# AdaLN block with gated causal scan and top-2 expert feed-forward

A Trainium2 kernel in Tile, and a series of changes to it. Each change is traced through the code, then its result is given.

`front` walks 16 blocks of four 128-token tiles through layer norm, the gated scan, a second norm and the router; `experts` loads and scales the expert weights beside it. Every eight token tiles, `dispatch` scatters 2048 rows from the Pool queue into per-expert slots in DRAM, and `list_tiles` works out on the chip which blocks of 128 slots to process, leaving their row offsets and expert numbers in `trow`. `moe_step` pipelines those tiles: `moe_load` reads a slot block by a register offset, the matrix products run on fp16 halves and then fp32, and `moe_down` scatters results to `y` by row number. `combine` reads `y` back, applies the gates and the residual, and stores the output. The framework orders instructions by their tile and DRAM accesses, and `no_dep` excuses pairs that touch different rows of one DRAM tensor.

## The reference

~~~python
import numpy as np
import jax
import jax.numpy as jnp
def _softmax(x, axis=-1):
    return jax.nn.softmax(x, axis=axis)
def _gelu(x):
    return jax.nn.gelu(x, approximate=True)
def _silu(x):
    return jax.nn.silu(x)
def _sigmoid(x):
    return jax.nn.sigmoid(x)
def _layernorm(x, axis=-1, eps=1e-05):
    m = jnp.mean(x, axis=axis, keepdims=True)
    v = jnp.var(x, axis=axis, keepdims=True)
    return (x - m) / jnp.sqrt(v + eps)
def _scatter_add(tgt, idx, src, axis=0):
    return tgt.at[idx].add(src)
def _segment_sum(src, seg, n):
    return jax.ops.segment_sum(src, seg, n)
kernel_name = 'mk_adaln_d1_jaxref_r8_be4a76'
def setup_inputs(seed: int=0):
    np.random.seed(seed)
    _w = jnp.asarray
    def _L0_attn_setup():
        import jax, jax.numpy as jnp
        import numpy as np
        def _prefix_scan_causal(x, a):
            def combine(c1, c2):
                a1, x1 = c1
                a2, x2 = c2
                return (a2 * a1, a2 * x1 + x2)
            _, h = jax.lax.associative_scan(combine, (a, x), axis=1)
            return h
        key = jax.random.key(seed)
        ks = jax.random.split(key, 4)
        B, S, D = (8, 512, 128)
        scale = 1.0 / np.sqrt(D)
        x = jax.random.normal(ks[0], (B, S, D), dtype=jnp.float32)
        Wg = jax.random.normal(ks[1], (D, D), dtype=jnp.float32) * scale
        Wv = jax.random.normal(ks[2], (D, D), dtype=jnp.float32) * scale
        Wd = jax.random.normal(ks[3], (D, D), dtype=jnp.float32) * scale
        bg = jnp.zeros((D,), jnp.float32)
        bv = jnp.zeros((D,), jnp.float32)
        bd = jnp.full((D,), 1.0, jnp.float32)
        return {'x': x, 'Wg': Wg, 'bg': bg, 'Wv': Wv, 'bv': bv, 'Wd': Wd, 'bd': bd}
    _L0_attn_in = _L0_attn_setup()
    def _L0_ffn_setup():
        import jax, jax.numpy as jnp
        import numpy as np
        D, H, O, E, TOPK = (128, 512, 128, 8, 2)
        B, L = (2, 256)
        ROUTE_SCALE = 1.0
        key = jax.random.key(seed)
        ks = jax.random.split(key, 7)
        gb = float(np.sqrt(6.0 / (E + D)))
        return {'x': jax.random.normal(ks[0], (B, L, D), dtype=jnp.float32), 'gate_w': jax.random.uniform(ks[1], (E, D), jnp.float32, -gb, gb), 'gate_b': jnp.zeros((E,), jnp.float32), 'w1': jax.random.normal(ks[2], (E, D, H), jnp.float32) * 0.02, 'b1': jnp.zeros((E, H), jnp.float32), 'w2': jax.random.normal(ks[3], (E, H, O), jnp.float32) * 0.02, 'b2': jnp.zeros((E, O), jnp.float32)}
    _L0_ffn_in = _L0_ffn_setup()
    _L0_c = _w((lambda *s: np.random.randn(*s).astype(np.float32) * 0.05)(32, 128))
    _L0_wmod = _w((lambda *s: np.random.randn(*s).astype(np.float32) * 0.05)(128, 6 * 128) * 128 ** (-0.5))
    _d = {'L0_attn_x': _L0_attn_in['x'], 'L0_attn_Wg': _L0_attn_in['Wg'], 'L0_attn_bg': _L0_attn_in['bg'], 'L0_attn_Wv': _L0_attn_in['Wv'], 'L0_attn_bv': _L0_attn_in['bv'], 'L0_attn_Wd': _L0_attn_in['Wd'], 'L0_attn_bd': _L0_attn_in['bd'], 'L0_ffn_gate_w': _L0_ffn_in['gate_w'], 'L0_ffn_gate_b': _L0_ffn_in['gate_b'], 'L0_ffn_w1': _L0_ffn_in['w1'], 'L0_ffn_b1': _L0_ffn_in['b1'], 'L0_ffn_w2': _L0_ffn_in['w2'], 'L0_ffn_b2': _L0_ffn_in['b2'], 'L0_c': _L0_c, 'L0_wmod': _L0_wmod}
    _x0 = _d['L0_attn_x']
    _d['L0_attn_x'] = jax.random.normal(jax.random.fold_in(jax.random.key(seed), 1), (32, 256, 128), dtype=_x0.dtype)
    del _x0
    return _d
def reference(L0_attn_x, L0_attn_Wg, L0_attn_bg, L0_attn_Wv, L0_attn_bv, L0_attn_Wd, L0_attn_bd, L0_ffn_gate_w, L0_ffn_gate_b, L0_ffn_w1, L0_ffn_b1, L0_ffn_w2, L0_ffn_b2, L0_c, L0_wmod):
    def _L0_attn_ref(x, Wg, bg, Wv, bv, Wd, bd):
        import jax, jax.numpy as jnp
        import numpy as np
        def _prefix_scan_causal(x, a):
            def combine(c1, c2):
                a1, x1 = c1
                a2, x2 = c2
                return (a2 * a1, a2 * x1 + x2)
            _, h = jax.lax.associative_scan(combine, (a, x), axis=1)
            return h
        g = jax.nn.sigmoid(jnp.einsum('bsd,ed->bse', x, Wg) + bg)
        a = jax.nn.sigmoid(jnp.einsum('bsd,ed->bse', x, Wd) + bd)
        v = jnp.einsum('bsd,ed->bse', x, Wv) + bv
        h = _prefix_scan_causal((1.0 - a) * v, a)
        return h * g
    def _L0_ffn_ref(x, gate_w, gate_b, w1, b1, w2, b2):
        import jax, jax.numpy as jnp
        import numpy as np
        D, H, O, E, TOPK = (128, 512, 128, 8, 2)
        B, L = (2, 256)
        ROUTE_SCALE = 1.0
        Bb, Ll, Dd = x.shape
        N = Bb * Ll
        x_flat = x.reshape(N, Dd)
        logits = x_flat @ gate_w.T + gate_b
        probs = jax.nn.softmax(logits * ROUTE_SCALE, axis=-1)
        topk_vals, topk_idx = jax.lax.top_k(probs, TOPK)
        dense_gate = jnp.zeros((N, E), probs.dtype).at[jnp.arange(N)[:, None], topk_idx].set(topk_vals)
        h = jax.nn.relu(jnp.einsum('nd,edh->neh', x_flat, w1) + b1)
        y = jnp.einsum('neh,eho->neo', h, w2) + b2
        out_flat = jnp.einsum('ne,neo->no', dense_gate, y)
        return out_flat.reshape(Bb, Ll, O)
    x = L0_attn_x
    mod = (_silu(L0_c) @ L0_wmod).reshape(L0_c.shape[0], 6, 1, -1)
    sa, ca, ga, sb, cb, gb = (mod[:, 0], mod[:, 1], mod[:, 2], mod[:, 3], mod[:, 4], mod[:, 5])
    ga = (2 * (ga >= 0) - 1) * jnp.maximum(jnp.abs(ga), 0.25)
    gb = (2 * (gb >= 0) - 1) * jnp.maximum(jnp.abs(gb), 0.25)
    h = _layernorm(x, axis=-1) * (1 + ca) + sa
    x = x + ga * _L0_attn_ref(h, L0_attn_Wg, L0_attn_bg, L0_attn_Wv, L0_attn_bv, L0_attn_Wd, L0_attn_bd)
    h = _layernorm(x, axis=-1) * (1 + cb) + sb
    x = x + gb * _L0_ffn_ref(h, L0_ffn_gate_w, L0_ffn_gate_b, L0_ffn_w1, L0_ffn_b1, L0_ffn_w2, L0_ffn_b2)
    return x
_drawn_inputs = setup_inputs
def setup_inputs(seed=0):
    import zlib
    import numpy as np
    out = dict(_drawn_inputs(seed))
    spreads = {'L0_attn_bg': (0.0, 0.8),
     'L0_attn_bv': (0.0, 0.632),
     'L0_attn_bd': (1.0, 0.6),
     'L0_ffn_gate_b': (0.0, 0.8),
     'L0_ffn_b1': (0.0, 0.8),
     'L0_ffn_b2': (0.0, 0.612)}
    factors = {'L0_ffn_gate_w': 3.684, 'L0_ffn_w1': 6.886, 'L0_ffn_w2': 5.409}
    for name, (base, spread) in spreads.items():
        noise = np.random.default_rng([zlib.crc32(name.encode()), seed]).standard_normal(out[name].shape)
        drawn = base * np.exp(spread * noise) if base else spread * noise
        out[name] = jnp.asarray(drawn.astype(out[name].dtype))
    for name, factor in factors.items():
        out[name] = (out[name] * factor).astype(out[name].dtype)
    return out
~~~

## The kernel

This version passes the check below.

~~~python
from contextlib import ExitStack
import concourse.bass as bass
import concourse.tile as tile
from concourse import mybir
from concourse.masks import make_identity
from concourse._compat import with_exitstack
F32 = mybir.dt.float32
F16 = mybir.dt.float16
BF16 = mybir.dt.bfloat16
I32 = mybir.dt.int32
AF = mybir.ActivationFunctionType
ALU = mybir.AluOpType
AX = mybir.AxisListType
PSUM = bass.MemoryType.PSUM
DRAM = bass.MemoryType.DRAM
ENG = mybir.EngineType
P = 128
E = 8
HID = 512
NCH = HID // P
NB_S = 32
SEQ = 256
NTOK = NB_S * SEQ
NTILE = NTOK // P
EPS = 1e-5
ROW = 132
TPB = 4
RT = 8
EPOCHS = (48, 16)
LEAD = 4
WPK = HID + NCH
NWB = 4
WHY = "worked out on the chip within these bounds"
@with_exitstack
def adaln_block_kernel(ctx, tc, x, wgT, bg, wvT, bv, wdT, bd, gwT, gateb, w1, b1, w2, b2, cT, wmod, out):
    nc = tc.nc
    def pool(name, bufs, **kw):
        return ctx.enter_context(tc.tile_pool(name=name, bufs=bufs, **kw))
    cpool = pool("cpool", 1)
    sm = pool("sm", 2)
    wk = pool("wk", 2)
    rows_p = pool("rows", 2)
    mo = pool("mo", 3)
    dr = pool("dr", 1, space=DRAM)
    ps1 = pool("ps1", 4, space=PSUM)
    ps_h = pool("ps_h", 2, space=PSUM)
    ps_x = pool("ps_x", 1, space=PSUM)
    ps_y = pool("ps_y", 1, space=PSUM)
    def const(shape, dt, name):
        return cpool.tile(shape, dt, tag=name, name=name)
    xts = {}
    def p1_load(blk):
        xts[blk] = wk.tile([P, TPB, P], F32, tag="xt", name="xt", bufs=4)
        nc.sync.dma_start(
            xts[blk], x[blk * TPB * P : (blk + 1) * TPB * P, :].rearrange("(t p) d -> p t d", p=P)
        )
    p1_load(0)
    cts = const([P, NB_S], F32, "cts")
    nc.scalar.dma_start(cts, cT)
    wms = const([P, 6 * P], F32, "wms")
    nc.scalar.dma_start(wms, wmod)
    p1_load(1)
    wq = {}
    for n, src in (("d", wdT), ("v", wvT), ("g", wgT)):
        wq[n] = const([P, P], F32, f"w{n}")
        nc.scalar.dma_start(wq[n], src)
    bq = {}
    for n, src in (("g", bg), ("v", bv), ("d", bd)):
        bq[n] = const([P, 1], F32, f"b{n}")
        nc.sync.dma_start(bq[n], src)
    gws = const([P, E], F32, "gws")
    nc.sync.dma_start(gws, gwT)
    gbias = const([P, E], F32, "gbias")
    nc.sync.dma_start(gbias, gateb.partition_broadcast(P))
    w2s = const([P, E, NCH, P], F32, "w2s")
    b2s = const([P, E, P], F32, "b2s")
    ident = const([P, P], F32, "ident")
    make_identity(nc, ident)
    trim = const([P, P], BF16, "trim")
    nc.gpsimd.memset(trim, 0.0)
    nc.gpsimd.affine_select(
        out=trim, in_=trim, pattern=[[1, P]], compare_op=ALU.is_gt, fill=-1.0, base=0, channel_multiplier=-1
    )
    ones = const([P, P], BF16, "ones")
    nc.gpsimd.memset(ones, 1.0)
    smask = const([P, E, RT], F32, "smask")
    nc.gpsimd.memset(smask, 1.0)
    nc.gpsimd.memset(smask[:, :, 0:1], 0.0)
    ecol_i = const([P, E], I32, "ecol_i")
    nc.gpsimd.iota(ecol_i, pattern=[[1, E]], base=0, channel_multiplier=0)
    ecol = const([P, E], F32, "ecol")
    nc.gpsimd.tensor_copy(ecol, ecol_i)
    desc = const([P, E], F32, "desc")
    nc.gpsimd.tensor_scalar(desc, ecol, -1.0, float(E), ALU.mult, ALU.add)
    pcol_i = const([P, 1], I32, "pcol_i")
    nc.gpsimd.iota(pcol_i, pattern=[[0, 1]], base=0, channel_multiplier=1)
    pcol = const([P, 1], F32, "pcol")
    nc.gpsimd.tensor_copy(pcol, pcol_i)
    pcol128 = const([P, 1], F32, "pcol128")
    nc.gpsimd.tensor_scalar(pcol128, pcol, float(P), None, ALU.mult)
    sig = const([P, NB_S], F32, "sig")
    nc.scalar.activation(sig, cts, AF.Sigmoid)
    sc = const([P, NB_S], F32, "sc")
    nc.vector.tensor_tensor(sc, cts, sig, ALU.mult)
    pm = ps1.tile([P, 512], F32, tag="ps1", name="pm")
    for j in range(6):
        nc.tensor.matmul(
            pm[:, j * NB_S : (j + 1) * NB_S], wms[:, j * P : (j + 1) * P], sc, start=True, stop=True
        )
    md = const([P, 6, NB_S], F32, "md")
    nc.vector.tensor_copy(md.rearrange("p a b -> p (a b)"), pm[:, : 6 * NB_S])
    sa, ga_r, sb, gb_r = (md[:, i, :] for i in (0, 2, 3, 5))
    ca1 = const([P, NB_S], F32, "ca1")
    nc.vector.tensor_scalar(ca1, md[:, 1, :], 1.0, None, ALU.add)
    bq["nd"] = const([P, 1], F32, "bnd")
    nc.vector.tensor_scalar(bq["nd"], bq["d"], -1.0, None, ALU.mult)
    def clamped(src, name):
        sg = const([P, NB_S], F32, name + "_s")
        nc.vector.tensor_scalar(sg, src, 0.0, 2.0, ALU.is_ge, ALU.mult)
        mag = const([P, NB_S], F32, name + "_m")
        nc.vector.scalar_tensor_tensor(mag, src, -1.0, src, ALU.mult, ALU.max)
        nc.vector.tensor_scalar(mag, mag, 0.25, None, ALU.max)
        o = const([P, NB_S], F32, name)
        nc.vector.scalar_tensor_tensor(o, sg, -1.0, mag, ALU.add, ALU.mult)
        return o
    ga = clamped(ga_r, "ga")
    def pow2(m, name):
        pt = ps1.tile([P, 512], F32, tag="ps1", name="pt")
        nc.tensor.transpose(pt[:1, :P], m, ident)
        o = const([1, 1], F32, name + "_o")
        nc.vector.tensor_reduce(o, pt[:1, :P], AX.X, ALU.max)
        nc.vector.tensor_scalar(o, o, 2.0**-30, 2.0**60, ALU.max, ALU.min)
        ud = const([1, 2], I32, name + "_ud")
        nc.vector.tensor_scalar(ud[:, 1:2], o.bitcast(I32), 0x7F800000, None, ALU.bitwise_and)
        nc.vector.tensor_scalar(ud[:, 0:1], ud[:, 1:2], -1.0, float(268 << 23), ALU.mult, ALU.add)
        nc.vector.tensor_scalar(ud[:, 1:2], ud[:, 1:2], float(-(14 << 23)), None, ALU.add)
        pb = ps1.tile([P, 512], F32, tag="ps1", name="pb")
        one = const([1, P], F32, name + "_1")
        nc.vector.memset(one, 1.0)
        nc.tensor.matmul(pb[:, :2], one, ud.bitcast(F32), start=True, stop=True)
        r = const([P, 2], F32, name + "_r")
        nc.vector.tensor_copy(r, pb[:, :2])
        return r
    cb1 = const([P, NB_S], F32, "cb1")
    nc.vector.tensor_scalar(cb1, md[:, 4, :], 1.0, None, ALU.add)
    xb = const([P, 4], F32, "xb")
    nc.vector.tensor_reduce(xb[:, 0:1], cb1, AX.X, ALU.max, apply_absolute_value=True)
    nc.vector.tensor_reduce(xb[:, 1:2], sb, AX.X, ALU.max, apply_absolute_value=True)
    nc.vector.scalar_tensor_tensor(xb[:, 2:3], xb[:, 0:1], 11.4, xb[:, 1:2], ALU.mult, ALU.add)
    sx = pow2(xb[:, 2:3], "sx")
    cbs = const([P, NB_S], F32, "cbs")
    nc.vector.tensor_scalar(cbs, cb1, sx[:, 0:1], None, ALU.mult)
    sbs = const([P, NB_S], F32, "sbs")
    nc.vector.tensor_scalar(sbs, sb, sx[:, 0:1], None, ALU.mult)
    gwi = const([P, P + E], F32, "gwi")
    nc.vector.tensor_copy(gwi[:, :P], ident)
    nc.vector.tensor_scalar(gwi[:, P:], gws, sx[:, 1:2], None, ALU.mult)
    x1 = const([P, NTILE, P], F32, "x1")
    gates = const([P, NTILE, 2], F32, "gates")
    gbb = const([P, NB_S, P], F32, "gbb")
    w1f = gbb.rearrange("p b d -> p (b d)").rearrange("p (e h) -> p e h", e=E)
    w1p = const([P, E, WPK], F32, "w1p")
    w1h = w1p[:, :, :HID].bitcast(F16)[:, :, :HID]
    w1l = w1p[:, :, :HID].bitcast(F16)[:, :, HID:]
    b1s = w1p[:, :, HID:]
    wbuf = [const([P, WPK], F32, f"wbuf{i}") for i in range(NWB)]
    def experts():
        for e in range(E):
            nc.sync.dma_start(w1f[:, e, :], w1[e])
            yield
        nc.scalar.dma_start(b1s, b1)
        nc.scalar.dma_start(b2s.rearrange("p e d -> p (e d)"), b2.partition_broadcast(P))
        wm = const([P, E + 1], F32, "wm")
        for e in range(E):
            nc.scalar.dma_start(w2s[:, e], w2[:, e])
            nc.vector.tensor_reduce(wm[:, e : e + 1], w1f[:, e, :], AX.X, ALU.max, apply_absolute_value=True)
            yield
        nc.vector.tensor_reduce(wm[:, E:], wm[:, :E], AX.X, ALU.max)
        sw = pow2(wm[:, E:], "sw")
        both = const([P, 2], F32, "both")
        nc.vector.tensor_tensor(both, sx, sw, ALU.mult)
        yield
        nc.vector.tensor_scalar(b1s, b1s, both[:, 0:1], None, ALU.mult)
        for e in range(E):
            nc.scalar.activation(w1h[:, e, :], w1f[:, e, :], AF.Copy, scale=sw[:, 0:1])
            nc.vector.scalar_tensor_tensor(
                w1l[:, e, :], w1f[:, e, :], sw[:, 0:1], w1h[:, e, :], ALU.mult, ALU.subtract
            )
            nc.vector.tensor_scalar(w2s[:, e], w2s[:, e], both[:, 1:2], None, ALU.mult)
            yield
        gbt = clamped(gb_r, "gbt")
        pg = ps1.tile([P, 512], F32, tag="ps1", name="pg")
        nc.tensor.transpose(pg[:NB_S, :P], gbt, ident)
        gbrow = const([NB_S, P], F32, "gbrow")
        nc.vector.tensor_copy(gbrow, pg[:NB_S, :P])
        gb_d = dr.tile([NB_S, P], F32, name="gb_d")
        nc.scalar.dma_start(gb_d, gbrow)
        nc.scalar.dma_start(
            gbb.rearrange("p b d -> p (b d)"), gb_d.rearrange("b d -> (b d)").partition_broadcast(P)
        )
        yield
    def stats(src, tag):
        n = TPB
        st = sm.tile([P, n, 6], F32, tag=tag + "st", name=tag + "st")
        for t in range(n):
            nc.vector.bn_stats(st[:, t, :], src[:, t, :])
        def new(nm, dt=F32):
            return sm.tile([P, n], dt, tag=tag + nm, name=tag + nm)
        mean, v, t, y = new("m"), new("v"), new("t"), new("y")
        yi = new("yi", I32)
        nc.vector.tensor_tensor(t, st[:, :, 1], st[:, :, 4], ALU.subtract)
        nc.vector.scalar_tensor_tensor(t, t, 0.25, t, ALU.mult, ALU.mult)
        nc.vector.scalar_tensor_tensor(v, st[:, :, 2], EPS * P, st[:, :, 5], ALU.add, ALU.add)
        nc.vector.scalar_tensor_tensor(v, v, 1.0 / P, t, ALU.mult, ALU.add)
        nc.vector.tensor_tensor(mean, st[:, :, 1], st[:, :, 4], ALU.add)
        nc.vector.tensor_scalar(mean, mean, 0.5, None, ALU.mult)
        nc.vector.tensor_scalar(yi, v.bitcast(I32), 1, None, ALU.arith_shift_right)
        nc.vector.tensor_scalar(y.bitcast(I32), yi, -1.0, float(0x5F3759DF), ALU.mult, ALU.add)
        for _ in range(3):
            nc.vector.tensor_tensor(t, y, y, ALU.mult)
            nc.vector.scalar_tensor_tensor(t, t, -0.5, v, ALU.mult, ALU.mult)
            nc.vector.scalar_tensor_tensor(y, t, 1.5, y, ALU.add, ALU.mult)
        return mean, y
    def normed(src, mr, tag):
        xn = wk.tile([P, TPB, P], F32, tag=tag, name=tag)
        for t in range(TPB):
            nc.vector.tensor_scalar(
                xn[:, t, :], src[:, t, :], mr[0][:, t : t + 1], mr[1][:, t : t + 1], ALU.subtract, ALU.mult
            )
        return xn
    def to_channels(xn, b0, mul, add, tag):
        pt = ps1.tile([P, 512], F32, tag="ps1", name="pt")
        for t in range(TPB):
            nc.tensor.transpose(pt[:, t * P : (t + 1) * P], xn[:, t, :], ident)
        o = wk.tile([P, TPB * P], F32, tag=tag, name=tag)
        for b in range(2):
            s = slice(b * SEQ, (b + 1) * SEQ)
            nc.scalar.activation(
                o[:, s],
                pt[:, s],
                AF.Identity,
                bias=add[:, b0 + b : b0 + b + 1],
                scale=mul[:, b0 + b : b0 + b + 1],
            )
        return o
    def p1_attn(B):
        b0, xt = B["b0"], xts[B["blk"]]
        mr = stats(xt, "a")
        yield
        xn = normed(xt, mr, "xn")
        yield
        hT = to_channels(xn, b0, ca1, sa, "hT")
        yield
        z = {}
        for n in ("d", "v", "g"):
            z[n] = ps1.tile([P, 512], F32, tag="ps1", name="z" + n)
            nc.tensor.matmul(z[n], wq[n], hT, start=True, stop=True)
        oma = wk.tile([P, 512], F32, tag="oma", name="oma")
        nc.scalar.activation(oma, z["d"], AF.Sigmoid, bias=bq["nd"], scale=-1.0)
        a = B["a"] = wk.tile([P, 512], F32, tag="a", name="a")
        nc.scalar.activation(a, z["d"], AF.Sigmoid, bias=bq["d"])
        vi = B["vi"] = wk.tile([P, 512], F32, tag="vi", name="vi")
        nc.vector.scalar_tensor_tensor(vi, z["v"], bq["v"], oma, ALU.add, ALU.mult)
        g = B["g"] = wk.tile([P, 512], F32, tag="g", name="g")
        nc.scalar.activation(g, z["g"], AF.Sigmoid, bias=bq["g"])
        yield
    def p1_scan(B):
        b0, t0 = B["b0"], B["t0"]
        h = wk.tile([P, 512], F32, tag="h", name="h")
        hg = wk.tile([P, 512], F32, tag="hg", name="hg")
        pb = ps1.tile([P, 512], F32, tag="ps1", name="pb")
        for b in range(2):
            s = slice(b * SEQ, (b + 1) * SEQ)
            nc.vector.tensor_tensor_scan(h[:, s], B["a"][:, s], B["vi"][:, s], 0.0, ALU.mult, ALU.add)
            nc.vector.scalar_tensor_tensor(
                hg[:, s], h[:, s], ga[:, b0 + b : b0 + b + 1], B["g"][:, s], ALU.mult, ALU.mult
            )
            for t in (2 * b, 2 * b + 1):
                nc.tensor.transpose(pb[:, t * P : (t + 1) * P], hg[:, t * P : (t + 1) * P], ident)
        yield
        xo = x1[:, t0 : t0 + TPB, :]
        nc.vector.tensor_tensor(
            xo.rearrange("p t d -> p (t d)"), pb, xts.pop(B["blk"]).rearrange("p t d -> p (t d)"), ALU.add
        )
        yield
        mr = stats(xo, "b")
        yield
        B["xn"] = normed(xo, mr, "xn2")
        yield
    def p1_rows(B, rows, lg):
        r0 = B["r0"]
        h2 = to_channels(B["xn"], B["b0"], cbs, sbs, "h2")
        yield
        for t in range(0, TPB, 2):
            pr = ps1.tile([P, 512], F32, tag="ps1", name="pr")
            prv = pr[:, : 2 * (P + E)].rearrange("p (t f) -> p t f", t=2)
            for u in range(2):
                nc.tensor.matmul(
                    prv[:, u, :], h2[:, (t + u) * P : (t + u + 1) * P], gwi, start=True, stop=True
                )
            nc.vector.tensor_tensor(
                lg[:, r0 + t : r0 + t + 2, :],
                prv[:, :, P:],
                gbias.unsqueeze(1).to_broadcast([P, 2, E]),
                ALU.add,
            )
            nc.scalar.copy(rows[:, r0 + t : r0 + t + 2, 0, :P], prv[:, :, :P])
            nc.vector.tensor_copy(
                rows[:, r0 + t : r0 + t + 2, 1, :P], rows[:, r0 + t : r0 + t + 2, 0, :P]
            )
            yield
    def pick(pr, oh, m, n):
        nc.vector.tensor_reduce(m, pr, AX.X, ALU.max)
        q = sm.tile([P, n, E], F32, tag="pq", name="pq")
        nc.vector.tensor_tensor(q, pr, m.unsqueeze(2).to_broadcast([P, n, E]), ALU.is_equal)
        nc.vector.tensor_tensor(q, q, desc.unsqueeze(1).to_broadcast([P, n, E]), ALU.mult)
        mq = sm.tile([P, n], F32, tag="pmq", name="pmq")
        nc.vector.tensor_reduce(mq, q, AX.X, ALU.max)
        nc.vector.tensor_tensor(oh, q, mq.unsqueeze(2).to_broadcast([P, n, E]), ALU.is_equal)
    def route(G, lg, t0):
        n = RT
        bc = lambda a: a.unsqueeze(2).to_broadcast([P, n, E])
        m = sm.tile([P, n], F32, tag="rm", name="rm")
        nc.vector.tensor_reduce(m, lg, AX.X, ALU.max)
        pr = sm.tile([P, n, E], F32, tag="pr", name="pr")
        nc.vector.tensor_tensor(pr, lg, bc(m), ALU.subtract)
        nc.scalar.activation(pr, pr, AF.Exp)
        s = sm.tile([P, n], F32, tag="rs", name="rs")
        nc.vector.tensor_reduce(s, pr, AX.X, ALU.add)
        nc.vector.reciprocal(s, s)
        nc.vector.tensor_tensor(pr, pr, bc(s), ALU.mult)
        oh = sm.tile([P, 2, n, E], F32, tag="oh", name="oh")
        pick(pr, oh[:, 0], gates[:, t0 : t0 + n, 0], n)
        nc.vector.scalar_tensor_tensor(pr, oh[:, 0], -2.0, pr, ALU.mult, ALU.add)
        pick(pr, oh[:, 1], gates[:, t0 : t0 + n, 1], n)
        ohb = sm.tile([P, E, n], BF16, tag="ohb", name="ohb")
        nc.vector.tensor_tensor(ohb.rearrange("p e t -> p t e"), oh[:, 0], oh[:, 1], ALU.add)
        ohf = ohb.rearrange("p e t -> p (e t)")
        pk = ps1.tile([P, 512], F32, tag="ps1", name="pk")
        nc.tensor.matmul(pk[:, : E * n], ones, ohf, start=True, stop=True)
        nc.tensor.matmul(pk[:, E * n : 2 * E * n], trim, ohf, start=True, stop=True)
        inc = sm.tile([P, E, n], F32, tag="inc", name="inc")
        nc.vector.tensor_tensor_scan(
            inc.rearrange("p e t -> p (e t)"),
            smask.rearrange("p e t -> p (e t)"),
            pk[:, : E * n],
            0.0,
            ALU.mult,
            ALU.add,
        )
        pos = sm.tile([P, E, n], F32, tag="pos", name="pos")
        nc.vector.tensor_tensor(pos, inc, G["base"].unsqueeze(2).to_broadcast([P, E, n]), ALU.add)
        nc.vector.tensor_tensor(
            pos.rearrange("p e t -> p (e t)"),
            pk[:, E * n : 2 * E * n],
            pos.rearrange("p e t -> p (e t)"),
            ALU.add,
        )
        nbase = sm.tile([P, E], F32, tag="base", name="base", bufs=3)
        nc.vector.tensor_tensor(nbase, G["base"], inc[:, :, n - 1], ALU.add)
        G["base"] = nbase
        for c in range(2):
            nc.vector.tensor_tensor(oh[:, c], oh[:, c], pos.rearrange("p e t -> p t e"), ALU.mult)
        idx = rows_p.tile([P, 2, n], I32, tag="idx", name="idx")
        idf = sm.tile([P, 2, n], F32, tag="idf", name="idf")
        nc.vector.tensor_reduce(idf, oh, AX.X, ALU.add)
        nc.vector.tensor_copy(idx, idf)
        return idx
    def no_dep(a, others, why):
        for b in others:
            tc.declare_no_dep(a, b, reason=why)
    def dispatch(G, k, rows, lg):
        idx = route(G, lg, G["t0"] + k * RT)
        for t in range(RT):
            for c in range(2):
                i = nc.gpsimd.indirect_dma_start(
                    out=G["slots"][:, :],
                    out_offset=bass.IndirectOffsetOnAxis(ap=idx[:, c, t : t + 1], axis=0),
                    in_=rows[:, t, c, :],
                    in_offset=None,
                ).ins
                no_dep(i, G["scatters"], "each slot is written once")
                no_dep(i, G["reads"], "the tiles read so far are of earlier slots")
                G["scatters"].append(i)
    def open_epoch(gi):
        tg = EPOCHS[gi]
        cap = tg * P + P
        G = {"t0": sum(EPOCHS[:gi]), "tg": tg, "cap": cap, "scatters": [], "reads": [], "backs": [], "n": 0}
        G["slots"] = dr.tile([E * cap + P, ROW], F32, name=f"slots{gi}")
        G["y"] = dr.tile([2 * tg * P, P], F32, name=f"y{gi}")
        ecap = G["ecap"] = const([P, E], F32, f"ecap{gi}")
        nc.gpsimd.tensor_scalar(ecap, ecol, float(cap), None, ALU.mult)
        ecapj = G["ecapj"] = const([P, E], F32, f"ecapj{gi}")
        nc.gpsimd.tensor_scalar(ecapj, ecap, pcol128, None, ALU.add)
        G["base"] = ecap
        done = G["done"] = sm.tile([P, E], F32, tag="done", name="done")
        nc.gpsimd.memset(done, 0.0)
        zr = G["zr"] = const([P, ROW], F32, f"zr{gi}")
        nc.gpsimd.memset(zr, 0.0)
        nc.gpsimd.iota(zr[:, P:].bitcast(I32), pattern=[[0, ROW - P]], base=2 * tg * P, channel_multiplier=1)
        ids = G["ids"] = const([P, tg, 2], I32, f"ids{gi}")
        nc.gpsimd.iota(ids, pattern=[[2 * P, tg], [1, 2]], base=0, channel_multiplier=2)
        return G
    def list_tiles(G, k):
        last = (k + 1) * RT == G["tg"]
        upto = 2 * G["tg"] + E - 1 if last else max(0, 2 * RT * (k + 1) - (E - 1))
        K = upto - G["n"]
        G["n"] = upto
        cap = float(G["cap"])
        def new(nm, w=E, dt=F32):
            return sm.tile([P, w], dt, tag="l" + nm, name="l" + nm)
        nt, ni, end, start, ge, sel = new("nt"), new("ni", E, I32), new("end"), new("st"), new("ge"), new("se")
        if last:
            pi = sm.tile([1, E], I32, tag="pi", name="pi")
            nc.vector.tensor_copy(pi, G["base"][0:1, :])
            for e in range(E):
                if e % 4 == 0:
                    _, at = nc.values_load_multi_w_load_instructions(
                        pi[0:1, e : e + 4],
                        engines=[ENG.SP],
                        min_val=0,
                        max_val=E * G["cap"],
                        skip_runtime_bounds_check_because=WHY,
                    )
                i = nc.sync.dma_start(G["slots"][bass.ds(at[e % 4], P), :], G["zr"]).ins
                no_dep(i, G["scatters"], "each slot is written once")
                no_dep(i, G["reads"], "the tiles read so far are of earlier slots")
                G["scatters"].append(i)
            i = nc.sync.dma_start(G["slots"][E * G["cap"] :, :], G["zr"]).ins
            no_dep(i, G["scatters"], "the last slots are no expert's")
            no_dep(i, G["reads"], "the tiles read so far are of earlier slots")
            G["scatters"].append(i)
        nc.vector.scalar_tensor_tensor(nt, G["base"], float(P - 1 if last else 0), G["ecap"], ALU.add, ALU.subtract)
        nc.vector.tensor_copy(ni, nt)
        nc.vector.tensor_scalar(ni, ni, 7, None, ALU.arith_shift_right)
        nc.vector.tensor_copy(nt, ni)
        nc.vector.tensor_tensor(nt, nt, G["done"], ALU.subtract)
        nc.vector.tensor_tensor_scan(end, smask[:, 0, 1:2].to_broadcast([P, E]), nt, 0.0, ALU.mult, ALU.add)
        nc.vector.tensor_tensor(start, end, nt, ALU.subtract)
        nc.vector.tensor_scalar(ge, end, pcol, None, ALU.is_le)
        nc.vector.scalar_tensor_tensor(sel, start, pcol, ge, ALU.is_le, ALU.subtract)
        tl = new("tl", 2)
        nc.vector.tensor_reduce(tl[:, 1:2], ge, AX.X, ALU.add)
        nc.vector.tensor_tensor(end, G["done"], start, ALU.subtract)
        nc.vector.scalar_tensor_tensor(end, end, float(P), G["ecapj"], ALU.mult, ALU.add)
        nc.vector.tensor_tensor(end, end, sel, ALU.mult)
        nc.vector.tensor_reduce(tl[:, 0:1], end, AX.X, ALU.add)
        if last:
            none = new("no", 1)
            nc.vector.tensor_scalar(none, tl[:, 1:2], float(E), None, ALU.is_ge)
            nc.vector.scalar_tensor_tensor(tl[:, 0:1], none, E * cap, tl[:, 0:1], ALU.mult, ALU.add)
        else:
            nc.vector.tensor_scalar(start, start, -1.0, float(K), ALU.mult, ALU.add)
            nc.vector.scalar_tensor_tensor(start, start, 0.0, nt, ALU.max, ALU.min)
            done = sm.tile([P, E], F32, tag="done", name="done")
            nc.vector.tensor_tensor(done, G["done"], start, ALU.add)
            G["done"] = done
        nc.vector.tensor_scalar(tl[:, 1:2], tl[:, 1:2], float(E - 1), None, ALU.min)
        pt = ps1.tile([P, 512], F32, tag="ps1", name="ptl")
        for f in range(2):
            nc.tensor.matmul(pt[:1, f * P : (f + 1) * P], tl[:, f : f + 1], ident, start=True, stop=True)
        trow = rows_p.tile([1, 2 * P], I32, tag="trow", name="trow", bufs=3)
        nc.vector.tensor_copy(trow, pt[:1, : 2 * P])
        n0 = len(G["scatters"])
        for j in range(K):
            tiles.append({"G": G, "j": j, "trow": trow, "seen": n0})
    tiles = []
    at = {"load": 0, "weights": 0, "turn": 0, "up": 0, "down": 0}
    regs = {}
    def moe_load(T):
        G, j, trow = T["G"], T["j"], T["trow"]
        if j % 4 == 0:
            kw = dict(min_val=0, skip_runtime_bounds_check_because=WHY)
            _, regs["row"] = nc.values_load_multi_w_load_instructions(
                trow[0:1, j : j + 4], engines=[ENG.SP], max_val=E * G["cap"], **kw
            )
            _, regs["e"] = nc.values_load_multi_w_load_instructions(
                trow[0:1, P + j : P + j + 4], engines=[ENG.SP, ENG.PE, ENG.DVE], max_val=E - 1, **kw
            )
        T["e"] = regs["e"][j % 4]
        xs = T["xs"] = mo.tile([P, ROW], F32, tag="xs", name="xs", bufs=LEAD + 3)
        i = nc.sync.dma_start(xs, G["slots"][bass.ds(regs["row"][j % 4], P), :]).ins
        no_dep(i, G["scatters"][T["seen"] :], "slots of later tiles")
        G["reads"].append(i)
    def moe_weights(T):
        wb = T["wb"] = wbuf[at["weights"] % NWB]
        nc.sync.dma_start(wb.unsqueeze(1), w1p[:, bass.ds(T["e"], 1), :])
    def moe_turn(T):
        px = ps_x.tile([P, 512], F32, tag="px", name="px")
        nc.tensor.transpose(px[:, :P], T["xs"][:, :P], ident)
        xh = T["xh"] = mo.tile([P, P], F16, tag="xh", name="xh")
        xl = T["xl"] = mo.tile([P, P], F16, tag="xl", name="xl")
        nc.scalar.copy(xh, px[:, :P])
        nc.vector.tensor_tensor(xl, px[:, :P], xh, ALU.subtract)
    def moe_up(T):
        ph = ps_h.tile([P, 512], F32, tag="ph", name="ph")
        hh = T["hh"] = mo.tile([P, HID], F32, tag="hh", name="hh")
        wh = T["wb"][:, :HID].bitcast(F16)
        for c in range(NCH):
            s = slice(c * P, (c + 1) * P)
            lo = slice(HID + c * P, HID + (c + 1) * P)
            nc.tensor.matmul(ph[:, s], wh[:, s], T["xh"], start=True, stop=False)
            nc.tensor.matmul(ph[:, s], wh[:, s], T["xl"], start=False, stop=False)
            nc.tensor.matmul(ph[:, s], wh[:, lo], T["xh"], start=False, stop=True)
        for c in range(NCH):
            s = slice(c * P, (c + 1) * P)
            nc.scalar.activation(hh[:, s], ph[:, s], AF.Relu, bias=T["wb"][:, HID + c : HID + c + 1])
    def moe_down(T):
        G, e = T["G"], T["e"]
        py = ps_y.tile([P, 512], F32, tag="py", name="py")
        w2f = w2s.rearrange("p e c d -> p (e c d)")
        for c in range(NCH):
            s = slice(c * P, (c + 1) * P)
            nc.tensor.matmul(
                py[:, :P], T["hh"][:, s], w2f[:, bass.ds(e * HID + c * P, P)], start=c == 0, stop=c == NCH - 1
            )
        yt = mo.tile([P, P], F32, tag="yt", name="yt")
        b2f = b2s.rearrange("p e d -> p (e d)")
        nc.vector.tensor_tensor(yt, py[:, :P], b2f[:, bass.ds(e * P, P)], ALU.add)
        i = nc.gpsimd.indirect_dma_start(
            out=G["y"][:, :],
            out_offset=bass.IndirectOffsetOnAxis(ap=T["xs"][:, P : P + 1].bitcast(I32), axis=0),
            in_=yt,
            in_offset=None,
            bounds_check=2 * G["tg"] * P - 1,
            oob_is_err=False,
        ).ins
        no_dep(i, G["backs"], "each row of y is written once")
        G["backs"].append(i)
    def moe_step(drain=False):
        n = len(tiles)
        if at["down"] >= n:
            return False
        i = at["up"]
        for f, name, k in (
            (moe_load, "load", i + LEAD),
            (moe_weights, "weights", i + NWB - 1),
            (moe_turn, "turn", i + 1),
            (moe_up, "up", i),
            (moe_down, "down", i - 1),
        ):
            while at[name] <= min(k, n - 1):
                f(tiles[at[name]])
                at[name] += 1
        if i >= n and drain:
            while at["down"] < n:
                moe_down(tiles[at["down"]])
                at["down"] += 1
        return True
    def combine(G, b):
        t0 = G["t0"] + b * TPB
        yb = mo.tile([P, TPB, 2, P], F32, tag="yb", name="yb", bufs=2)
        nc.sync.dma_start(
            yb.rearrange("p t c d -> p t (c d)"),
            G["y"][b * TPB * 2 * P : (b + 1) * TPB * 2 * P, :].rearrange("(t p c) d -> p t (c d)", p=P, c=2),
        )
        o = mo.tile([P, TPB, P], F32, tag="o", name="o", bufs=2)
        for t in range(TPB):
            nc.scalar.activation(o[:, t, :], yb[:, t, 0, :], AF.Copy, scale=gates[:, t0 + t, 0:1])
            nc.vector.scalar_tensor_tensor(
                o[:, t, :], yb[:, t, 1, :], gates[:, t0 + t, 1:2], o[:, t, :], ALU.mult, ALU.add
            )
        ov = o.rearrange("p (b t) d -> p b t d", b=2)
        nc.vector.tensor_tensor(
            ov,
            ov,
            gbb[:, t0 // 2 : t0 // 2 + 2, :].unsqueeze(2).to_broadcast([P, 2, 2, P]),
            ALU.mult,
        )
        nc.vector.tensor_tensor(o, o, x1[:, t0 : t0 + TPB, :], ALU.add)
        nc.sync.dma_start(out[t0 * P : (t0 + TPB) * P, :].rearrange("(t p) d -> p t d", p=P), o)
    def together(gens):
        gens = list(gens)
        while gens:
            for g in list(gens):
                try:
                    next(g)
                except StopIteration:
                    gens.remove(g)
            yield
    def front():
        n = NTILE // TPB
        bl = [{"blk": i, "t0": TPB * i, "b0": 2 * i, "r0": i * TPB % RT} for i in range(n)]
        gi, G, k = -1, None, 0
        for s in range(n + 2):
            if 2 <= s + 2 < n:
                p1_load(s + 2)
            gens = []
            if s < n:
                gens.append(p1_attn(bl[s]))
            if 0 <= s - 1 < n:
                gens.append(p1_scan(bl[s - 1]))
            if s >= 2:
                B = bl[s - 2]
                if G is None or B["t0"] == G["t0"] + G["tg"]:
                    gi += 1
                    G = open_epoch(gi)
                    epochs.append(G)
                    k = 0
                if B["r0"] == 0:
                    rows = rows_p.tile([P, RT, 2, ROW], F32, tag="rows", name="rows")
                    lg = rows_p.tile([P, RT, E], F32, tag="lg", name="lg")
                    nc.vector.tensor_copy(
                        rows[:, :, :, P:].bitcast(I32),
                        G["ids"][:, k * RT : (k + 1) * RT, :].unsqueeze(3).to_broadcast([P, RT, 2, ROW - P]),
                    )
                gens.append(p1_rows(B, rows, lg))
            yield from together(gens)
            if s >= 2 and (B["r0"] + TPB) % RT == 0:
                dispatch(G, k, rows, lg)
                yield
                list_tiles(G, k)
                k += 1
                yield
    epochs = []
    fr = front()
    ex = experts()
    step = 0
    acc = 0.0
    for _ in fr:
        if step >= 2:
            next(ex, None)
            next(ex, None)
        if tiles:
            for _ in ex:
                pass
        step += 1
        acc += RATE
        while acc >= 1.0:
            acc -= 1.0
            if not moe_step():
                acc = 0.0
                break
    done_c = {}
    left = [(G, b) for G in epochs for b in range(G["tg"] // TPB)]
    while moe_step(drain=True):
        if left and left[0][0] is not epochs[-1] and at["down"] > sum(2 * G["tg"] + E - 1 for G in epochs[:1]) + 1:
            combine(*left.pop(0))
    for c in left:
        combine(*c)
RATE = 1.6
_INS = ["x", "wgT", "bg", "wvT", "bv", "wdT", "bd", "gwT", "gateb", "w1", "b1", "w2", "b2", "cT", "wmod"]
def kernel(**inputs):
    import numpy as np
    import concourse.bacc as bacc
    from concourse.bass_utils import run_bass_kernel_spmd
    i = {k: np.asarray(v) for k, v in inputs.items()}
    col = lambda a: a.reshape(-1, 1)
    arrays = {
        "x": i["L0_attn_x"].reshape(NTOK, P),
        "wgT": i["L0_attn_Wg"].T,
        "bg": col(i["L0_attn_bg"]),
        "wvT": i["L0_attn_Wv"].T,
        "bv": col(i["L0_attn_bv"]),
        "wdT": i["L0_attn_Wd"].T,
        "bd": col(i["L0_attn_bd"]),
        "gwT": i["L0_ffn_gate_w"].T,
        "gateb": i["L0_ffn_gate_b"],
        "w1": i["L0_ffn_w1"],
        "b1": i["L0_ffn_b1"].reshape(E, NCH, P).transpose(2, 0, 1),
        "w2": i["L0_ffn_w2"].reshape(E, NCH, P, P).transpose(2, 0, 1, 3),
        "b2": i["L0_ffn_b2"].reshape(-1),
        "cT": i["L0_c"].T,
        "wmod": i["L0_wmod"],
    }
    arrays = {k: np.ascontiguousarray(v) for k, v in arrays.items()}
    nc = bacc.Bacc("TRN2", target_bir_lowering=False, num_devices=1)
    args = [
        nc.dram_tensor(f"in_{k}", arrays[k].shape, mybir.dt.from_np(arrays[k].dtype), kind="ExternalInput").ap()
        for k in _INS
    ]
    args.append(nc.dram_tensor("out", (NTOK, P), F32, kind="ExternalOutput").ap())
    with tile.TileContext(nc) as tc:
        adaln_block_kernel(tc, *args)
    r = run_bass_kernel_spmd(nc, [{f"in_{k}": v for k, v in arrays.items()}], core_ids=[0])
    return r.results[0]["out"].reshape(NB_S, SEQ, P)
~~~

## The check

Each version is built for the chip and then run in the instruction-level simulator with its race detector on. The run must end, and the outputs must be finite and agree with the reference within bounds. A version can fail by a data race (a PSUM bank conflict among them), a semaphore race, a deadlock, NaN or inf, wrong values, a read of memory that it has not written, or a refusal by the build. The simulator fills memory that was never written with NaN and refuses most reads of bytes that still belong to an earlier tile. Tile gives a tile its slot at its first write; tiles of one tag take their slots in the order in which the code first writes them, while other ready work may be reordered; a deadlock over slots is found when the kernel is built.

## Change 1, to the kernel above

~~~diff
--- before.py
+++ after.py
@@ -30,6 +30,8 @@
 LEAD = 4
 WPK = HID + NCH
 NWB = 4
+DATA = mybir.DependencyInfo(mybir.DependencyClass.Sync, mybir.DependencyReason.DATA)
+ORDER = mybir.DependencyInfo(mybir.DependencyClass.NoSync, mybir.DependencyReason.SCHED_ONLY)
 WHY = "worked out on the chip within these bounds"
 @with_exitstack
 def adaln_block_kernel(ctx, tc, x, wgT, bg, wvT, bv, wdT, bd, gwT, gateb, w1, b1, w2, b2, cT, wmod, out):
@@ -73,6 +75,7 @@
     gbias = const([P, E], F32, "gbias")
     nc.sync.dma_start(gbias, gateb.partition_broadcast(P))
     w2s = const([P, E, NCH, P], F32, "w2s")
+    b1s = const([P, E, NCH], F32, "b1s")
     b2s = const([P, E, P], F32, "b2s")
     ident = const([P, P], F32, "ident")
     make_identity(nc, ident)
@@ -368,20 +371,30 @@
         return idx
     def no_dep(a, others, why):
         for b in others:
-            tc.declare_no_dep(a, b, reason=why)
+            tc.declare_no_dep(a, b, query=mybir.DependencyQuery.ANY_SYNC, reason=why)
     def dispatch(G, k, rows, lg):
         idx = route(G, lg, G["t0"] + k * RT)
         for t in range(RT):
             for c in range(2):
-                i = nc.gpsimd.indirect_dma_start(
-                    out=G["slots"][:, :],
-                    out_offset=bass.IndirectOffsetOnAxis(ap=idx[:, c, t : t + 1], axis=0),
-                    in_=rows[:, t, c, :],
-                    in_offset=None,
-                ).ins
-                no_dep(i, G["scatters"], "each slot is written once")
-                no_dep(i, G["reads"], "the tiles read so far are of earlier slots")
-                G["scatters"].append(i)
+                pending.append((G, idx[:, c, t : t + 1], rows[:, t, c, :]))
+    chain = [None]
+    def in_order(i):
+        if CHAIN and chain[0] is not None:
+            tc.add_manual_dep(i, chain[0].name, ORDER, reason="in this order on Pool")
+        chain[0] = i
+    def scatter(n):
+        for _ in range(min(n, len(pending))):
+            G, at, src = pending.pop(0)
+            i = nc.gpsimd.indirect_dma_start(
+                out=G["slots"][:, :],
+                out_offset=bass.IndirectOffsetOnAxis(ap=at, axis=0),
+                in_=src,
+                in_offset=None,
+            ).ins
+            no_dep(i, G["scatters"], "each slot is written once")
+            no_dep(i, G["reads"], "the tiles read so far are of earlier slots")
+            G["scatters"].append(i)
+            in_order(i)
     def open_epoch(gi):
         tg = EPOCHS[gi]
         cap = tg * P + P
@@ -411,6 +424,7 @@
             return sm.tile([P, w], dt, tag="l" + nm, name="l" + nm)
         nt, ni, end, start, ge, sel = new("nt"), new("ni", E, I32), new("end"), new("st"), new("ge"), new("se")
         if last:
+            scatter(len(pending))
             pi = sm.tile([1, E], I32, tag="pi", name="pi")
             nc.vector.tensor_copy(pi, G["base"][0:1, :])
             for e in range(E):
@@ -461,14 +475,18 @@
             nc.tensor.matmul(pt[:1, f * P : (f + 1) * P], tl[:, f : f + 1], ident, start=True, stop=True)
         trow = rows_p.tile([1, 2 * P], I32, tag="trow", name="trow", bufs=3)
         nc.vector.tensor_copy(trow, pt[:1, : 2 * P])
-        n0 = len(G["scatters"])
+        n0 = len(G["scatters"]) + len(pending)
         for j in range(K):
-            tiles.append({"G": G, "j": j, "trow": trow, "seen": n0})
+            tiles.append({"G": G, "j": j, "trow": trow, "seen": n0, "step": clock[0]})
+    pending = []
     tiles = []
+    clock = [0]
     at = {"load": 0, "weights": 0, "turn": 0, "up": 0, "down": 0}
     regs = {}
     def moe_load(T):
         G, j, trow = T["G"], T["j"], T["trow"]
+        if len(G["scatters"]) < T["seen"]:
+            scatter(len(pending))
         if j % 4 == 0:
             kw = dict(min_val=0, skip_runtime_bounds_check_because=WHY)
             _, regs["row"] = nc.values_load_multi_w_load_instructions(
@@ -481,6 +499,8 @@
         xs = T["xs"] = mo.tile([P, ROW], F32, tag="xs", name="xs", bufs=LEAD + 3)
         i = nc.sync.dma_start(xs, G["slots"][bass.ds(regs["row"][j % 4], P), :]).ins
         no_dep(i, G["scatters"][T["seen"] :], "slots of later tiles")
+        for w in G["scatters"][: T["seen"]]:
+            tc.add_manual_dep(i, w.name, DATA, reason="slots of this tile")
         G["reads"].append(i)
     def moe_weights(T):
         wb = T["wb"] = wbuf[at["weights"] % NWB]
@@ -514,7 +534,7 @@
             nc.tensor.matmul(
                 py[:, :P], T["hh"][:, s], w2f[:, bass.ds(e * HID + c * P, P)], start=c == 0, stop=c == NCH - 1
             )
-        yt = mo.tile([P, P], F32, tag="yt", name="yt")
+        yt = mo.tile([P, P], F32, tag="yt", name="yt", bufs=6)
         b2f = b2s.rearrange("p e d -> p (e d)")
         nc.vector.tensor_tensor(yt, py[:, :P], b2f[:, bass.ds(e * P, P)], ALU.add)
         i = nc.gpsimd.indirect_dma_start(
@@ -527,8 +547,11 @@
         ).ins
         no_dep(i, G["backs"], "each row of y is written once")
         G["backs"].append(i)
+        in_order(i)
     def moe_step(drain=False):
         n = len(tiles)
+        while not drain and n and tiles[n - 1]["step"] + DELAY > clock[0]:
+            n -= 1
         if at["down"] >= n:
             return False
         i = at["up"]
@@ -618,6 +641,7 @@
     step = 0
     acc = 0.0
     for _ in fr:
+        scatter(SPREAD)
         if step >= 2:
             next(ex, None)
             next(ex, None)
@@ -625,6 +649,7 @@
             for _ in ex:
                 pass
         step += 1
+        clock[0] = step
         acc += RATE
         while acc >= 1.0:
             acc -= 1.0
@@ -639,6 +664,10 @@
     for c in left:
         combine(*c)
 RATE = 1.6
+SPREAD = 2
+DELAY = 12
+CHAIN = True
+ORDERED = set()
 _INS = ["x", "wgT", "bg", "wvT", "bv", "wdT", "bd", "gwT", "gateb", "w1", "b1", "w2", "b2", "cT", "wmod"]
 def kernel(**inputs):
     import numpy as np
~~~

The change queues dispatch scatters in `pending`, issues them gradually in a chained Pool order, delays tiles by `DELAY` steps, and pairs `ANY_SYNC` in `no_dep` with manual `DATA` dependencies. Two things are to be checked: whether every `pending` scatter is issued before the `rows` and `idx` slots it reads are needed again, and whether each `moe_load` waits for every scatter filling its slots.

`front` spends twelve yields per list: five rounds for each of two blocks, one after `dispatch`, one after `list_tiles`; the last list comes one yield sooner, because its final block takes four rounds. Counted from 0, the `dispatch` of list m appends 16 entries to `pending` before yield 20 + 12m, and `scatter(SPREAD)` issues two per yield, so the last goes at yield 27 + 12m. `rows` and `idx` have two slots each. This `rows` slot is next written at yield 34 + 12m and this `idx` slot no earlier than 43 + 12m. A closing list issues its remainder through `scatter(len(pending))`. Every reader precedes the reuse.

`n0 = len(G["scatters"]) + len(pending)` counts only one epoch, because the closing list empties `pending`. The `DELAY` gate opens list m at yield 32 + 12m, after its 16 scatters, and `moe_load` itself issues any that are missing. `pop(0)` keeps the order, so `G["scatters"][: T["seen"]]` contains every write to the listed slots, and each gets a synchronising `DATA` edge. Queue order would not do: the Trainium skill's DMA page leaves dependent DMAs to completion semaphores. `ORDER` edges reach only earlier instructions, so they close no circle.

Verdict: it passes the check.

Result: the version passed the check.

## Change 2, to the kernel above

This one passes the check and is taken as given; a later change starts from it.

~~~diff
--- before.py
+++ after.py
@@ -30,6 +30,7 @@
 LEAD = 4
 WPK = HID + NCH
 NWB = 4
+DATA = mybir.DependencyInfo(mybir.DependencyClass.Sync, mybir.DependencyReason.DATA)
 WHY = "worked out on the chip within these bounds"
 @with_exitstack
 def adaln_block_kernel(ctx, tc, x, wgT, bg, wvT, bv, wdT, bd, gwT, gateb, w1, b1, w2, b2, cT, wmod, out):
@@ -46,6 +47,8 @@
     ps_h = pool("ps_h", 2, space=PSUM)
     ps_x = pool("ps_x", 1, space=PSUM)
     ps_y = pool("ps_y", 1, space=PSUM)
+    if ORDERED:
+        ctx.enter_context(tc.manual_schedule(engines=ORDERED))
     def const(shape, dt, name):
         return cpool.tile(shape, dt, tag=name, name=name)
     xts = {}
@@ -461,10 +464,12 @@
             nc.tensor.matmul(pt[:1, f * P : (f + 1) * P], tl[:, f : f + 1], ident, start=True, stop=True)
         trow = rows_p.tile([1, 2 * P], I32, tag="trow", name="trow", bufs=3)
         nc.vector.tensor_copy(trow, pt[:1, : 2 * P])
-        n0 = len(G["scatters"])
+        n0 = len(G["scatters"]) + len(pending)
         for j in range(K):
-            tiles.append({"G": G, "j": j, "trow": trow, "seen": n0})
+            tiles.append({"G": G, "j": j, "trow": trow, "seen": n0, "step": clock[0]})
+    pending = []
     tiles = []
+    clock = [0]
     at = {"load": 0, "weights": 0, "turn": 0, "up": 0, "down": 0}
     regs = {}
     def moe_load(T):
@@ -481,6 +486,8 @@
         xs = T["xs"] = mo.tile([P, ROW], F32, tag="xs", name="xs", bufs=LEAD + 3)
         i = nc.sync.dma_start(xs, G["slots"][bass.ds(regs["row"][j % 4], P), :]).ins
         no_dep(i, G["scatters"][T["seen"] :], "slots of later tiles")
+        for w in G["scatters"][: T["seen"]]:
+            tc.add_manual_dep(i, w.name, DATA, reason="slots of this tile")
         G["reads"].append(i)
     def moe_weights(T):
         wb = T["wb"] = wbuf[at["weights"] % NWB]
@@ -529,6 +536,8 @@
         G["backs"].append(i)
     def moe_step(drain=False):
         n = len(tiles)
+        while not drain and n and tiles[n - 1]["step"] + DELAY > clock[0]:
+            n -= 1
         if at["down"] >= n:
             return False
         i = at["up"]
@@ -625,6 +634,7 @@
             for _ in ex:
                 pass
         step += 1
+        clock[0] = step
         acc += RATE
         while acc >= 1.0:
             acc -= 1.0
@@ -639,6 +649,8 @@
     for c in left:
         combine(*c)
 RATE = 1.6
+DELAY = 8
+ORDERED = set()
 _INS = ["x", "wgT", "bg", "wvT", "bv", "wdT", "bd", "gwT", "gateb", "w1", "b1", "w2", "b2", "cT", "wmod"]
 def kernel(**inputs):
     import numpy as np
~~~

## Change 3, on top of change 1

~~~diff
--- before.py
+++ after.py
@@ -48,6 +48,8 @@
     ps_h = pool("ps_h", 2, space=PSUM)
     ps_x = pool("ps_x", 1, space=PSUM)
     ps_y = pool("ps_y", 1, space=PSUM)
+    if ORDERED:
+        ctx.enter_context(tc.manual_schedule(engines=ORDERED))
     def const(shape, dt, name):
         return cpool.tile(shape, dt, tag=name, name=name)
     xts = {}
@@ -75,7 +77,6 @@
     gbias = const([P, E], F32, "gbias")
     nc.sync.dma_start(gbias, gateb.partition_broadcast(P))
     w2s = const([P, E, NCH, P], F32, "w2s")
-    b1s = const([P, E, NCH], F32, "b1s")
     b2s = const([P, E, P], F32, "b2s")
     ident = const([P, P], F32, "ident")
     make_identity(nc, ident)
@@ -534,7 +535,7 @@
             nc.tensor.matmul(
                 py[:, :P], T["hh"][:, s], w2f[:, bass.ds(e * HID + c * P, P)], start=c == 0, stop=c == NCH - 1
             )
-        yt = mo.tile([P, P], F32, tag="yt", name="yt", bufs=6)
+        yt = mo.tile([P, P], F32, tag="yt", name="yt")
         b2f = b2s.rearrange("p e d -> p (e d)")
         nc.vector.tensor_tensor(yt, py[:, :P], b2f[:, bass.ds(e * P, P)], ALU.add)
         i = nc.gpsimd.indirect_dma_start(
@@ -547,11 +548,8 @@
         ).ins
         no_dep(i, G["backs"], "each row of y is written once")
         G["backs"].append(i)
-        in_order(i)
     def moe_step(drain=False):
         n = len(tiles)
-        while not drain and n and tiles[n - 1]["step"] + DELAY > clock[0]:
-            n -= 1
         if at["down"] >= n:
             return False
         i = at["up"]
~~~

The change removes the `DELAY` gate, the chaining of `moe_down` writes, the six-slot `yt` and the unwritten `b1s` tile, and adds a `manual_schedule` hook guarded by `ORDERED`. Two things are to be checked: whether `moe_load` issues all `pending` scatters counted in `T["seen"]` before reading, and whether the `yt` slots can always be freed when Pool orders those writes freely.

The first `dispatch` puts 16 entries in `pending`, and two are issued at that yield. `list_tiles` then counts `n0` = 2 + 14 = 16. At its own yield two more go out, and with no gate `moe_step` runs at once: `moe_load` finds 4 < 16 and calls `scatter(len(pending))`, which issues the other 12 before the read. The read then takes a `DATA` edge to each of `G["scatters"][: T["seen"]]`. In the closing list of the first epoch `n0` is 96 + 9 = 105, all issued; second-epoch entries in `pending` do not disturb the test, which reads the tile's own `G`. The `if tiles:` loop makes sure that `experts` has finished before this first step, so the weights are written.

`yt` now takes the three slots of `mo`. Each `yt` has two accessors, the Vector add and the indirect DMA on the next lines. That DMA needs its own `yt` and `xs`; `no_dep` excuses it from the other writes to `y`, and the Pool chain now links scatters alone. When tile d + 3 asks for a slot, both accessors of tile d stand earlier in the code and wait on nothing later, so the slot comes free.

Verdict: it passes the check.

Result: the version passed the check.

## Change 4, on top of change 2

This one passes the check and is taken as given; later changes start from it.

~~~diff
--- before.py
+++ after.py
@@ -464,10 +464,9 @@
             nc.tensor.matmul(pt[:1, f * P : (f + 1) * P], tl[:, f : f + 1], ident, start=True, stop=True)
         trow = rows_p.tile([1, 2 * P], I32, tag="trow", name="trow", bufs=3)
         nc.vector.tensor_copy(trow, pt[:1, : 2 * P])
-        n0 = len(G["scatters"]) + len(pending)
+        n0 = len(G["scatters"])
         for j in range(K):
             tiles.append({"G": G, "j": j, "trow": trow, "seen": n0, "step": clock[0]})
-    pending = []
     tiles = []
     clock = [0]
     at = {"load": 0, "weights": 0, "turn": 0, "up": 0, "down": 0}
~~~

## Change 5, on top of change 4

~~~diff
--- before.py
+++ after.py
@@ -371,7 +371,7 @@
         return idx
     def no_dep(a, others, why):
         for b in others:
-            tc.declare_no_dep(a, b, reason=why)
+            tc.declare_no_dep(a, b, query=mybir.DependencyQuery.ANY_SYNC, reason=why)
     def dispatch(G, k, rows, lg):
         idx = route(G, lg, G["t0"] + k * RT)
         for t in range(RT):
~~~

The change passes `query=mybir.DependencyQuery.ANY_SYNC` to `tc.declare_no_dep` in `no_dep`, which serves the dispatch scatters, the slot reads and the writes to `G["y"]`. Two things are to be checked: whether `combine` waits for every write in `G["backs"]` to the rows it reads, and whether each `moe_load` waits for every write in `G["scatters"][: T["seen"]]`.

For `G["y"]`, `no_dep` names pairs of one write from `moe_down` and an earlier one. Their rows come from `ids`, 256t + 2p + c, distinct for every token and choice; padding rows carry 2·tg·128 + p, beyond `bounds_check`, and are dropped. No pair writes a byte in common, so withdrawing every synchronising dependency between its two members leaves no race between those two. `combine` reads `y` through `nc.sync.dma_start`, which belongs to no such pair; its read-after-write dependencies on the writes come from access tracking, and it is issued after every tile of its epoch has passed `moe_down`.

For the slots, the pairs are scatter with scatter, scatter with an earlier read, and load with `G["scatters"][T["seen"] :]`. With `DELAY = 8`, the second list opens at yield 40 and the third `dispatch` comes at yield 44, so some loads see 48 scatters with `seen` at 32. The excused 16 write at or above the base their list recorded, outside its full blocks. The first 32 each have an explicit `tc.add_manual_dep(i, w.name, DATA, ...)` of class Sync, an edge that names the two instructions itself. Each load waits for all its rows.

Verdict: it passes the check.

Result: the version passed the check.
